# A change to a kernel

A Trainium2 kernel in raw Bass. Each change is traced through the code before it is run; then its result is given, and at the end why.

## The inputs

From the reference program:

~~~python
kernel_name = 'mk_gps_d1_gnn_r16_95bb1b'
~~~

The reference program's inputs, by name, type and shape:

~~~text
x: float32 [3125, 256]
src: int32 [100000]
dst: int32 [100000]
edge_attr_16: float32 [100000, 16]
L0_gnn_W_l: float32 [256, 256]
L0_gnn_b_l: float32 [256]
L0_gnn_W_r: float32 [256, 256]
L0_gnn_b_r: float32 [256]
L0_gnn_W_e: float32 [256, 16]
L0_gnn_att: float32 [4, 64]
L0_gnn_bias: float32 [256]
L0_mix_Wq: float32 [4, 256, 256]
L0_mix_Wk: float32 [4, 256, 256]
L0_mix_Wv: float32 [4, 256, 256]
L0_mix_Wo: float32 [4, 256, 256]
L0_mix_bo: float32 [4, 256]
L0_mix_ln1_g: float32 [4, 256]
L0_mix_ln1_b: float32 [4, 256]
L0_mix_W1: float32 [4, 256, 1024]
L0_mix_b1: float32 [4, 1024]
L0_mix_W2: float32 [4, 1024, 256]
L0_mix_b2: float32 [4, 256]
L0_mix_ln2_g: float32 [4, 256]
L0_mix_ln2_b: float32 [4, 256]
L0_ffn_Wr: float32 [256, 8]
L0_ffn_W1s: float32 [256, 1024]
L0_ffn_b1s: float32 [1024]
L0_ffn_W2s: float32 [1024, 256]
L0_ffn_b2s: float32 [256]
L0_ffn_W1p: float32 [8, 256, 1024]
L0_ffn_b1p: float32 [8, 1024]
L0_ffn_W2p: float32 [8, 1024, 256]
L0_ffn_b2p: float32 [8, 256]
~~~

## The kernel

This version passes the check below. Parts that the changes do not touch are left out, as marked.

~~~python
from contextlib import ExitStack
import numpy as np
import concourse.bass as bass
from concourse import mybir
F32 = mybir.dt.float32
I32 = mybir.dt.int32
U32 = mybir.dt.uint32
ALU = mybir.AluOpType
ACT = mybir.ActivationFunctionType
AX = mybir.AxisListType
N, D = 3125, 256
P = 125
ROWS = (slice(0, 112), slice(112, P))
NT = N // P
GT = 5
NG = NT // GT
GN = GT * P
KC = D // 128
HALVES = ((0, 313), (313, 312))
DEPTH = 4
EXPERTS = 8
E, ED = 100000, 16
TE = 128
NTE = -(-E // TE)
# ... lines 25 to 56 left out
FF = 1024
FC = FF // 128
# ... lines 59 to 89 left out
def norm_rows(v, s, tag, n, src, dst, mv, rstd):
    v.wait_ge(s[tag + "_rstd"], n + 1)
    for j in range(GT):
        v.tensor_scalar(dst(j), src(j), mv[:, j, 0:1], rstd[:, j:j + 1],
                        ALU.subtract, ALU.mult).then_inc(s[tag + "_out"], 1)
# ... lines 95 to 108 left out
def normalised(v, s, tag, g, src, dst, mv, rstd):
    for t in range(g * GT, (g + 1) * GT):
        v.tensor_scalar(dst(t), src(t), mv[:, t, 0:1], rstd[:, t:t + 1], ALU.subtract, ALU.mult).then_inc(s[tag + "_out"], 1)
# ... lines 112 to 117 left out
def mixer(nc, s, XS, KK, ident, w, x, xn_d, sums_d, xx_d, ln1, scale0, HT, wide, kept, next_w, next_wr, next_b1, st):
    with ExitStack() as c:
        def sb(name, shape, dt=F32):
            return c.enter_context(nc.sbuf_tensor(name, shape, dt))
        def ps(name, shape):
            return c.enter_context(nc.psum_tensor(name, shape, F32))
# ... lines 124 to 160 left out
        pT = ps("m_pT", [128, 12, 128])
        pO = (pO0[:, 0:D], pT[:, 10:12, :].rearrange("p a b -> p (a b)"))
# ... lines 163 to 181 left out
        def _(sp):
# ... lines 183 to 210 left out
            for g in range(NG):
                tiles = slice(g * GT, (g + 1) * GT)
                sp.dma_start(KE[:, tiles, :], xx_d[:, tiles, :]).then_inc(s[f"m_whole{g}"], 16)
# ... lines 214 to 283 left out
        def _(pe):
# ... lines 285 to 353 left out
            def mlp_out(l, g, base, parity):
                out_rows(l, base, parity, lambda k, j: HID[:, k, j * P:(j + 1) * P], w2, FC,
                         T2(l, g + 1) + 1 if g < NG - 1 else PER_T * (l + 1) + FILL_LN1[1] + 1,
                         lambda k: pe.wait_ge(s["m_gelu"], FC * (NG * l + g) + k + 1 + 2))
            def hidden(l, g, chunks=range(FC)):
                for f in chunks:
                    b = 2 * (f % 2)
                    pe.wait_ge(s["m_gelu"], FC * (NG * l + g) + f + 1)
# ... lines 362 to 376 left out
            with pe.Fori(0, DEPTH) as l:
# ... lines 378 to 425 left out
                for m in range(KC):
                    pe.wait_ge(s["m_o_out"], PER_O * l + m + 1)
                    pe.matmul(pO[m], CT[:, m, :], wo[:, m, :], start=True, stop=True).then_inc(s["m_o_full"], 1)
# ... lines 429 to 445 left out
            pe.wait_ge(s["m_gelu"], FC * NG * DEPTH + 2)
# ... lines 447 to 456 left out
        def _(a):
            for t in range(2 * GT, 4 * GT):
                a.activation(KK[:, t, :], XS[:, t, :], ACT.Copy, scale=scale0[:, t:t + 1]).then_inc(s["m_first_out"], 1)
            with a.Fori(0, DEPTH) as l:
# ... lines 461 to 465 left out
                def q_exp(g):
                    a.wait_ge(s["m_qless"], NG * l + g + 1)
                    a.activation(queries(g), queries(g), ACT.Exp, scale=QK_SCALE).then_inc(s["m_qexp"], 1)
                def k_exp(g):
                    a.wait_ge(s["m_ksub"], NG * l + g + 1)
                    kg = KE[:, g * GT:(g + 1) * GT, :]
                    a.activation(kg, kg, ACT.Exp, scale=QK_SCALE).then_inc(s["m_kexp"], 1)
# ... lines 473 to 503 left out
                a.activation(MO[:, 1, :], pO[1], ACT.Copy, scale=rk[:, 1:2]).then_inc(s["m_o_out"], 1)
                a.wait_ge(s["m_ff_w"], 16 * FF_DMAS * l + 16 * FF_DMAS)
                with a.Fori(0, NG) as g:
                    a.wait_ge(s["m_o_full"], PER_O * l + 10 * g + 7)
                    for f in range(FC):
                        b = 2 * (f % 2)
                        a.wait_ge(s["m_hid"], FC * (NG * l + g) + f + 1)
# ... lines 511 to 521 left out
        def _(v):
# ... lines 523 to 538 left out
            def q_less(l, g):
                v.wait_ge(s["m_kq_act"], TILES * l + NT + g * GT + GT)
                v.tensor_reduce(qmax[:, :], by_heads(queries(g)), AX.X, ALU.max).then_inc(s["m_qmax"], 1)
                v.wait_ge(s["m_qmax"], NG * l + g + 1)
                v.tensor_tensor(by_heads(queries(g)), by_heads(queries(g)), qmax[:, :].unsqueeze(2).broadcast_to([P, GT * MH, MD]),
                                ALU.subtract).then_inc(s["m_qless"], 1)
# ... lines 545 to 564 left out
            def q_sum(l, g):
                v.wait_ge(s["m_qexp"], NG * l + g + 1)
                v.tensor_reduce(qsum[:, g, :], by_heads(queries(g)), AX.X, ALU.add).then_inc(s["m_qsum"], 1)
                v.wait_ge(s["m_qsum"], NG * l + g + 1)
                v.reciprocal(qrec[:, g, :], qsum[:, g, :]).then_inc(s["m_qrec"], 1)
# ... lines 570 to 576 left out
            def added(l, g, base, parity, tiles):
                for j in tiles:
                    v.wait_ge(s["m_o_full"], PER_O * l + base + j + 1)
                    x = row(XS, g, j)
                    v.tensor_tensor(x, x, pO[(j + parity) % 2][0:P, :], ALU.add).then_inc(s["m_o_out"], 1)
            def added_with_stats(l, g, base, parity, n):
                v.wait_ge(s["m_biased"], 2 * NG * l + n + 1)
                v.sem_inc(s["m_bias_seen"], 1)
                for j in range(GT + 1):
                    if j < GT:
                        added(l, g, base, parity, (j,))
                    if j:
                        v.wait_ge(s["m_o_out"], PER_O * l + base + j + 2)
                        v.sem_inc(s["m_ln_seen"], 1)
                        v.bn_stats(st[:, j - 1, :], row(XS, g, j - 1)).then_inc(s["m_ln_stats"], 1)
# ... lines 592 to 596 left out
            for g in range(2):
# ... lines 598 to 600 left out
                for j in range(GT):
                    t = g * GT + j
                    v.tensor_scalar(KK[:, t, :], XS[:, t, :], scale0[:, t:t + 1], None, ALU.mult).then_inc(s["m_ln_out"], 1)
# ... lines 604 to 610 left out
            def layer(l, last):
                def q_out(g):
                    out_transposed(PER_T * l + FILL_Q[g], group_cols(g))
                def k_less(g):
# ... lines 615 to 618 left out
                    v.tensor_tensor(kg, kg, pO0[0:P, 256:512].unsqueeze(1).broadcast_to([P, GT, D]), ALU.subtract).then_inc(s["m_ksub"], 1)
# ... lines 620 to 631 left out
                v.tensor_reduce(kcol[:, :], pO0[:, 0:D].rearrange("p (k n) -> p k n", k=KC)[:, :, 0:P], AX.X, ALU.max).then_inc(s["m_kcol"], 1)
# ... lines 633 to 660 left out
                v.reciprocal(rk[:, :], pO0[:, 0:KC]).then_inc(s["m_rk"], 1)
# ... lines 662 to 668 left out
                v.tensor_scalar(MO[:, 0, :], pO[0], rk[:, 0:1], None, ALU.mult).then_inc(s["m_o_out"], 1)
# ... lines 670 to 730 left out
def graph_attention(nc, s, zone, XS, ident, x, xn_d, g, sums_d, scratch, ln1, ln1_of, scale0):
    key_d, dl_d, eat_d, ea_d, xl_d, wl_d, tl_d, breaks_d, any_d = (scratch[n] for n in ("key", "dl", "eat", "ea", "xl", "wl", "tl", "breaks", "any"))
    by_head = lambda a: a.rearrange("p (h d) -> p h d", h=GH)
    with ExitStack() as keep:
        def kept(name, shape, dt=F32):
            return keep.enter_context(nc.sbuf_tensor(name, shape, dt))
# ... lines 737 to 743 left out
        with ExitStack() as c:
# ... lines 745 to 755 left out
            pT = c.enter_context(nc.psum_tensor("p_pT", [128, 12, 128], F32))
            pP = c.enter_context(nc.psum_tensor("p_pP", [128, 4, 512], F32))
            def sb(name, shape, dt=F32):
                return c.enter_context(nc.sbuf_tensor(name, shape, dt))
# ... lines 760 to 801 left out
            def _(sp):
                def x_group(q):
                    for r in ROWS:
                        sp.dma_start(XS[r, q * GT:(q + 1) * GT, :], x[r, q * GT:(q + 1) * GT, :]).then_inc(s[f"p_x{q}"], 16)
# ... lines 806 to 854 left out
            def _(a):
                def x_group(q):
                    for r in ROWS:
                        a.dma_start(XS[r, q * GT:(q + 1) * GT, :], x[r, q * GT:(q + 1) * GT, :]).then_inc(s[f"p_x{q}"], 16)
# ... lines 859 to 864 left out
                def group_out(q):
# ... lines 866 to 870 left out
                    for r in ROWS:
                        a.dma_start(xn_d[r, q * GT:(q + 1) * GT, :], XS[r, q * GT:(q + 1) * GT, :]).then_inc(s["p_xn_d"], 16)
# ... lines 873 to 989 left out
            def _(v):
                chain = s["i_chain"]
                done = [0]
                def then(ins):
                    done[0] += 1
                    ins.then_inc(chain, 1)
                    v.wait_ge(chain, done[0])
# ... lines 997 to 1002 left out
                def x_stats(q):
                    v.wait_ge(s[f"p_x{q}"], 32)
                    for t in range(q * GT, (q + 1) * GT):
                        v.bn_stats(st[:, t, :], XS[:, t, :]).then_inc(s["p_ln_stats"], 1)
# ... lines 1007 to 1080 left out
                def between(w):
# ... lines 1082 to 1087 left out
                    elif w == CASTS + 2:
                        v.wait_ge(s["i_next"], 1)
                        v.wait_ge(s["i_base"], 1)
                        v.tensor_tensor(dl[:, :, :], dst_f[:, :, :], base[:, :].unsqueeze(2).broadcast_to([128, CH, TE]), ALU.subtract).then_inc(s["i_dl"], 1)
# ... lines 1092 to 1111 left out
                    elif FLAGS + 4 <= w < FLAGS + 6:
                        n = w - FLAGS - 4
                        v.wait_ge(s["i_breaks"], n + 1)
                        v.tensor_reduce(anyb[:, n, :], beside[n], AX.X, ALU.min).then_inc(s["i_any"], 1)
# ... lines 1116 to 1121 left out
        with ExitStack() as mid:
            ACC = mid.enter_context(nc.sbuf_tensor("g_acc", [WN, NW, MW], F32))
            with ExitStack() as c:
                def sb(name, shape, dt=F32):
                    return c.enter_context(nc.sbuf_tensor(name, shape, dt))
# ... lines 1127 to 1190 left out
                def _(sp):
# ... lines 1192 to 1219 left out
                    def slot(i, base, t):
# ... lines 1221 to 1251 left out
                def _(p):
                    p.iota(node[:, :], pattern=[[0, 1]], base=0, channel_multiplier=1, allow_small_or_imprecise_dtypes=True).then_inc(s["a_const"], 1)
                    p.iota(nodes[:, :], pattern=[[1, WN]], base=0, channel_multiplier=0, allow_small_or_imprecise_dtypes=True).then_inc(s["a_const"], 1)
                    def slot(i, base, t):
# ... lines 1256 to 1278 left out
                def _(pe):
                    def slot(i, base, t):
# ... lines 1281 to 1362 left out
                def _(a):
                    def slot(i, base, t):
# ... lines 1365 to 1375 left out
                        elif tau == 4:
                            a.wait_ge(s["c_less"], n)
                            a.activation(fade[:, :], fade[:, :], ACT.Exp).then_inc(s["c_fade"], 1)
# ... lines 1379 to 1389 left out
                        if tau == 2:
                            a.wait_ge(s["c_diff"], n)
                            a.activation(PC[:, 0, :], FB[:, 1, :], ACT.Exp).then_inc(s["c_p"], 1)
                    a.wait_ge(s["a_opened"], 1)
                    rounds(a, slot)
                    tail(slot)
                @block.vector
                def _(v):
# ... lines 1398 to 1413 left out
                    def slot(i, base, t):
# ... lines 1415 to 1427 left out
                        if adding:
                            q = base + (t - ADD)
                            both = v.value_load(WP[0:1, (slice(q, q + 1) if isinstance(q, int) else bass.ds(q, 1))], min_val=0, max_val=1023)
# ... lines 1431 to 1461 left out
                        elif tau == 2:
                            v.wait_ge(s["c_max"], n)
                            v.tensor_tensor(FB[:, 1, :], scores, FB[:, 0, :], ALU.subtract).then_inc(s["c_diff"], 1)
                        elif tau == 3:
                            v.wait_ge(s["c_new"], n)
                            v.tensor_tensor(fade[:, :], by_item(ST[0:1, 1 - par, 0, 0:CP])[:, :, BI], pA[0:1, 0:GH], ALU.subtract).then_inc(s["c_step"], 1)
# ... lines 1468 to 1494 left out
                        if scoring:
                            wait(v, "a_gated1", base, t + 1)
                            i0 = IG * (t % BSTEPS)
                            v.tensor_reduce(AX_[:, t // BSTEPS, :, i0:i0 + IG].rearrange("p h i -> p i h"), R[:, :, :].rearrange("p i (h d) -> p i h d", h=GH),
                                            AX.X, ALU.add).then_inc(s["a_alpha"], 1)
                        if tau == 0:
                            v.wait_ge(s["c_rows"], n)
                            for d, way in enumerate((1, -1)):
# ... lines 1503 to 1509 left out
                    rounds(v, slot)
                    tail(slot)
            with ExitStack() as c:
                def sb(name, shape, dt=F32):
                    return c.enter_context(nc.sbuf_tensor(name, shape, dt))
# ... lines 1515 to 1543 left out
                def _(sp):
                    for n in range(4):
                        at = slice(n * NW // 4, (n + 1) * NW // 4)
                        sp.dma_start(XL[:, at, :], xl_d.rearrange("(w p) d -> p w d", p=WN)[:, at, :]).then_inc(s[f"e_xl{n}"], 16)
                    for k, v1 in enumerate(ln1_of):
                        sp.dma_start(ln1[:, k, :], v1).then_inc(s["e_ln1"], 16)
                    for q in range(NG):
                        sp.dma_start(XS[:, q * GT:(q + 1) * GT, :], xn_d[:, q * GT:(q + 1) * GT, :]).then_inc(s["e_xs"], 16)
                    for n in range(4):
                        at = slice(n * QUARTER, (n + 1) * QUARTER)
# ... lines 1554 to 1586 left out
                def _(a):
# ... lines 1588 to 1591 left out
                    def exps(n):
                        at = slice(n * HALF, (n + 1) * HALF)
                        a.wait_ge(s["e_less"], n + 1)
                        a.activation(e12[:, :, at, :], e12[:, :, at, :], ACT.Exp).then_inc(s["e_exp"], 1)
                    def own_rows(q):
                        for w in range(q * QUARTER, (q + 1) * QUARTER):
                            for h in range(GH):
                                part = slice(h * GW, h * GW + HD)
# ... lines 1600 to 1609 left out
                    for n in range(4):
                        at = slice(n * QUARTER, (n + 1) * QUARTER)
# ... lines 1612 to 1614 left out
                def _(v):
                    done = [0]
                    def then(ins):
                        done[0] += 1
                        ins.then_inc(s["e_chain"], 1)
                        v.wait_ge(s["e_chain"], done[0])
# ... lines 1621 to 1623 left out
                    then(v.reciprocal(deg1[:, :], deg1[:, :]))
# ... lines 1625 to 1631 left out
                    def pair_own(n):
                        v.wait_ge(s["e_gated"], n + 1)
                        v.tensor_reduce(two(own, n), two(EO, n).rearrange("p w (h d) -> p w h d", h=GH), AX.X, ALU.add).then_inc(s["e_owned"], 1)
                    def gates(n):
                        at = slice(n * HALF, (n + 1) * HALF)
                        v.wait_ge(s["e_owned"], (n + 1) * PAIRS_H)
                        then(v.tensor_tensor(m[:, at, :], cmax[:, at, :], own[:, at, :], ALU.max))
                        v.tensor_tensor(e12[:, 0, at, :], cmax[:, at, :], m[:, at, :], ALU.subtract)
                        v.tensor_tensor(e12[:, 1, at, :], own[:, at, :], m[:, at, :], ALU.subtract).then_inc(s["e_less"], 1)
                    def weights(n):
                        at = slice(n * HALF, (n + 1) * HALF)
# ... lines 1643 to 1646 left out
                        then(v.reciprocal(den[:, at, :], den[:, at, :]))
# ... lines 1648 to 1660 left out
                    def weighed(n):
                        at = slice(n * QUARTER, (n + 1) * QUARTER)
# ... lines 1663 to 1666 left out
                    def own_added(n):
                        at = slice(n * QUARTER, (n + 1) * QUARTER)
# ... lines 1669 to 1676 left out
UN = 2 * P
UNITS = -(-NT // 2)
FIRST = 4
BS = 256
HB = BS // 2
HALF_BLOCKS = (2 * N + EXPERTS * (HB - 1)) // HB
# ... lines 1683 to 1686 left out
THRS = -(-N // BS)
TOTAL = UNITS + BLOCKS
SHARED = EXPERTS
def experts(nc, s, XS, NR, ident, w, out, nr_d, y_d, HT, wide, kept, wr, b1, st):
    with ExitStack() as c:
        def sb(name, shape, dt=F32):
            return c.enter_context(nc.sbuf_tensor(name, shape, dt))
        def ps(name, shape):
            return c.enter_context(nc.psum_tensor(name, shape, F32))
        w2 = sb("f_w2", [128, (EXPERTS + 1) * FC, D])
# ... lines 1697 to 1699 left out
        HID = sb("f_hid", [128, 2, FC, BS])
# ... lines 1701 to 1708 left out
        spot = sb("f_spot", [P, HB])
# ... lines 1710 to 1721 left out
        rw = sb("f_rw", [P, NT, EXPERTS])
        rmax = sb("f_rmax", [P, NT])
        rsum = sb("f_rsum", [P, NT])
        rrec = rmax
        top = sb("f_top", [P, NT, 8])
        topi = sb("f_topi", [P, NT, 8], U32)
# ... lines 1728 to 1730 left out
        posi = topi[:, :, 0:2].rearrange("p t k -> p k t")
# ... lines 1732 to 1737 left out
        before = room[:, :].rearrange("p (b e) -> p b e", e=EXPERTS)
# ... lines 1739 to 1745 left out
        beyond = rw
# ... lines 1747 to 1757 left out
        pO = ps("f_pO", [128, 2, 512])
        pT = ps("f_pT", [128, 2, 512])
        Y1 = w2[0:P, 0:NT, :]
        pI = pT[:, 0, 256:256 + HALF_BLOCKS]
# ... lines 1762 to 1765 left out
            if not isinstance(b, int):
                return 16 * b + (32 if h == 0 else 16)
            return 16 * sum(len(tiles_in(a)) for a in range(h, b + 1, 2))
        block = c.enter_context(nc.Block())
        def last_turned(k, j):
            return pO[:, k, j * 128:j * 128 + P] if j < GT - 1 else pT[:, 1, k * 128:k * 128 + P]
        def unit_step(u):
# ... lines 1773 to 1778 stand in the diff
            for u in range(done, FIRST):
                unit(u)
            with eng.Fori(0, PAIRS // 2) as i:
                for h in range(2):
                    blk(2 * i + h, h)
            for b in range(PAIRS, BLOCKS):
                blk(b, b % 2)
            for u in range(FIRST, UNITS):
                unit(u)
        @block.sync
        def _(sp):
            def load(slot, W1, B1):
                sp.dma_start(w1[slot][:, :, :], chunked(W1)).then_inc(w1_sem[slot], 16)
                sp.dma_start(b1[:, slot, :], B1).then_inc(w1_sem[slot], 16)
            def free(G):
                sp.wait_ge(s["f_gelu"], FC * G - FC + 4)
                sp.sem_inc(s["f_seen"], 1)
            def load_b2(b, h):
                e = sp.value_load(table[0:1, 0, (slice(b, b + 1) if isinstance(b, int) else bass.ds(b, 1))], min_val=0, max_val=EXPERTS - 1)
                sp.wait_ge(s["f_drained"], 2 * (FIRST + b))
# ... lines 1799 to 1801 left out
            sp.dma_start(w2[:, SHARED * FC:, :], chunked(w["W2s"])).then_inc(s["f_w2s"], 16)
            for e in range(EXPERTS):
                sp.dma_start(w2[:, e * FC:(e + 1) * FC, :], chunked(w["W2p"][e])).then_inc(s["f_w2p"], 16)
            sp.wait_ge(s["f_table"], 1)
            def load_w1(b, h):
                e = sp.value_load(table[0:1, 0, (slice(b, b + 1) if isinstance(b, int) else bass.ds(b, 1))], min_val=0, max_val=EXPERTS - 1)
                free(FIRST + b)
# ... lines 1809 to 1816 left out
            free(FIRST + BLOCKS)
# ... lines 1818 to 1822 left out
            for g in range(NG):
                tiles = slice(g * GT, (g + 1) * GT)
                for k, to in enumerate((NR, Y1)):
                    for r in ROWS:
                        sp.dma_start(to[r, tiles, :], back[k, r, tiles, :]).then_inc(s[f"f_mine{g}"], 16)
            rows = out.rearrange("(t p) d -> p t d", p=P)
            def store(tiles):
                for r in ROWS:
                    sp.dma_start(rows[r, tiles, :], XS[r, tiles, :]).then_inc(s["f_stored"], 16)
            for g in range(NG):
                sp.wait_ge(s["f_done"], 2 * GT * (g + 1))
                store(slice(g * GT, (g + 1) * GT - (g == NG - 1)))
            sp.wait_ge(s["f_drained"], 2 * unit_step(UNITS - 1) + 3)
            store(slice(NT - 1, NT))
            sp.wait_ge(s["f_stored"], 32 * (NG + 1))
        @block.gpsimd
        def _(p):
# ... lines 1840 to 1846 left out
            p.iota(thr[:, :, :], pattern=[[HB, 2], [BS, THRS]], base=0, channel_multiplier=0,
# ... lines 1848 to 1854 left out
            p.iota(spot[:, :], pattern=[[1, HB]], base=0, channel_multiplier=0, allow_small_or_imprecise_dtypes=True).then_inc(s["f_const"], 1)
            p.iota(tile0[:, :], pattern=[[HB, HALF_BLOCKS]], base=0, channel_multiplier=0, allow_small_or_imprecise_dtypes=True).then_inc(s["f_const"], 1)
            p.iota(mine[:, :, :], pattern=[[N, 2], [1, NT]], base=1, channel_multiplier=NT, allow_small_or_imprecise_dtypes=True).then_inc(s["f_const"], 1)
            p.iota(nobody, pattern=[[HB, HALF_BLOCKS]], base=2 * N + 1, channel_multiplier=1, allow_small_or_imprecise_dtypes=True).then_inc(s["f_const"], 1)
# ... lines 1859 to 1864 left out
            def fetch(b, h):
                p.wait_ge(s["f_xgt"], b + 1)
                for r, c in enumerate(tiles_in(b)):
                    p.indirect_dma_start(out=XG[:, h, r, :], out_offset=None, in_=rows_of,
                                         in_offset=bass.IndirectOffsetOnAxis(ap=get[:, c:c + 1], axis=0)).then_inc(s[f"f_xg{h}"], 16)
            def store(b, h):
                for r, c in enumerate(tiles_in(b)):
                    p.wait_ge(s["f_drained"], 2 * (FIRST + b) + (4 if single(b) else 3 + r))
# ... lines 1873 to 1876 left out
            for b in range(BLOCKS):
                if b + 3 < BLOCKS:
                    fetch(b + 3, 1 - b % 2)
                store(b, b % 2)
            for h in range(2):
                p.wait_ge(s[f"f_y{h}"], landed(BLOCKS - 2 + h, h))
        @block.tensor
        def _(pe):
# ... lines 1885 to 1891 stand in the diff
                for f in chunks:
                    pe.wait_ge(s["f_gelu"], FC * G + f + 1)
                    for k in range(KC):
                        ins = pe.matmul(pH[:, f % 4, 0:n], w1[slot][:, k, f * 128:(f + 1) * 128], x(k),
                                        start=(k == 0), stop=(k == KC - 1))
                    ins.then_inc(s["f_hid"], 1)
            def hidden_unit(u, slot, chunks=range(FC)):
                at, n = u * UN, P * len(tiles_of(u))
                hidden(unit_step(u), slot, n, lambda k: HT[:, k, at:at + n], chunks)
            def hidden_block(b, h):
# ... lines 1902 to 1906 left out
                n = HB if single(b) else BS
                hidden(FIRST + b, h, n, lambda k: XGT[:, h, k, 0:n])
            def rows(G, hid, tiles, m, second, count=1):
                pe.wait_ge(s["f_gelu"], FC * G + FC + 4)
                for j in tiles:
                    pe.wait_ge(s["f_drained"], 2 * G + j + 1)
                    for f in range(FC):
                        ins = pe.matmul(pO[0:m, j, 0:D], HID[:, hid, f, j * m:(j + 1) * m], second(f), start=(f == 0), stop=(f == FC - 1))
                    ins.then_inc(s["f_rows"], count)
            def rows_unit(u, tiles=None):
                rows(unit_step(u), unit_step(u) % 2, tiles or range(len(tiles_of(u))), P, lambda f: w2[:, SHARED * FC + f, :])
            def rows_block(b, h):
                e8 = pe.value_load(table[0:1, 1, (slice(b, b + 1) if isinstance(b, int) else bass.ds(b, 1))],
                                   min_val=0, max_val=(EXPERTS - 1) * FC)
                rows(FIRST + b, h, range(1 if single(b) else 2), 128, lambda f: w2[:, bass.ds(e8 + f, 1), :].rearrange("p a d -> p (a d)"),
                     2 if single(b) else 1)
            def turn(b, h):
                pe.wait_ge(s["f_xgt"], b + 1)
                pe.wait_ge(s[f"f_xg{h}"], landed(b, h))
                for k in range(KC):
                    for r in range(1 if single(b) else 2):
                        ins = pe.transpose(pT[:, h, (2 * k + r) * 128:(2 * k + r + 1) * 128],
                                           XG[:, h, r, k * 128:(k + 1) * 128], ident[:, :])
# ... lines 1930 to 1965 stand in the diff
            rows_unit(2)
            pe.wait_ge(s["f_table"], 1)
            turn(0, 0)
            rows_unit(FIRST - 1)
            pe.wait_ge(s["f_w2p"], 16 * EXPERTS)
            hidden_block(0, 0)
            turn(1, 1)
# ... lines 1973 to 1985 left out
            hidden_unit(FIRST, 0)
            rows_block(BLOCKS - 1, 1)
            for u in range(FIRST + 1, UNITS):
                hidden_unit(u, 0)
                rows_unit(u - 1)
            rows_unit(UNITS - 1)
        @block.scalar
# ... lines 1993 to 2002 stand in the diff
                G = unit_step(u)
                gelus(G, 1 if u < FIRST else 0, G % 2, P * len(tiles_of(u)))
            unit(0)
# ... lines 2006 to 2014 stand in the diff
            def then(ins):
                done[0] += 1
                ins.then_inc(s["f_chain"], 1)
                v.wait_ge(s["f_chain"], done[0])
            v.sem_inc(s["f_gelu"], 4)
            v.sem_inc(s["f_drained"], 2)
            v.sem_inc(s["f_xgt"], 2)
            v.sem_inc(s["f_ln_stats"], GT)
            norm_scales(v, s, "f_ln", 0, st, mv, ve)
            norm_rows(v, s, "f_ln", 0, lambda j: row(XS, NG - 1, j), lambda j: row(NR, NG - 1, j), mv, rstd)
            of_last = HT[:, :, (NG - 1) * GN:].rearrange("p k (j q) -> p k j q", j=GT)
            v.wait_ge(s["f_t_full"], KC * GT)
# ... lines 2027 to 2048 stand in the diff
            lanes = lane[:, :].unsqueeze(1).broadcast_to([P, NT, EXPERTS])
            for n in range(2):
                ins = v.tensor_tensor(pick[:, n, :, :], lanes, spread(topf[:, :, n]), ALU.is_equal)
            then(ins)
            v.tensor_tensor(mask[:, :, :], pick[:, 0, :, :], pick[:, 1, :, :], ALU.add).then_inc(s["f_mask"], 1)
# ... lines 2054 to 2059 stand in the diff
            then(v.tensor_copy(tot[:, :, :], counted(1)))
            for e in range(EXPERTS):
                ins = v.tensor_tensor_scan(upto[:, :, e], zero[0:P, 0:NT], tot[:, :, e], 0.0, ALU.add, ALU.add)
            then(ins)
            then(v.tensor_tensor(over[:, :, :, :], upto[:, NT - 1, :].unsqueeze(1).unsqueeze(3).broadcast_to([P, 2, EXPERTS, THRS]),
                                 thr[:, :, :].unsqueeze(2).broadcast_to([P, 2, EXPERTS, THRS]), ALU.is_gt))
            then(v.tensor_reduce(nb[:, :, :], over[:, :, :, :], AX.X, ALU.add))
            v.tensor_tensor(rank[:, :, :], upto[:, :, :], tot[:, :, :], ALU.subtract)
            v.tensor_scalar(limit[:, :], nb[:, 1, :], float(BS), None, ALU.mult)
            v.tensor_tensor(odd[:, :], nb[:, 0, :], nb[:, 1, :], ALU.subtract)
# ... lines 2070 to 2072 left out
            v.tensor_tensor(base[:, :], nbi[:, :], nb[:, 1, :], ALU.subtract)
            then(v.tensor_tensor_scan(oddi[:, :], zero[0:P, 0:EXPERTS], odd[:, :], 0.0, ALU.add, ALU.add))
            v.tensor_scalar(spill[:, :], spill[:, :], 0.0, None, ALU.max)
            v.tensor_scalar(base[:, :], base[:, :], float(BS), None, ALU.mult)
            then(v.tensor_tensor(jump[:, :], oddi[:, :], odd[:, :], ALU.subtract))
# ... lines 2078 to 2080 left out
            then(v.tensor_scalar(jump[:, :], jump[:, :], float(HB), None, ALU.mult))
            v.tensor_tensor(rank[:, :, :], rank[:, :, :], base[:, :].unsqueeze(1).broadcast_to([P, NT, EXPERTS]), ALU.add)
            then(v.tensor_tensor(jump[:, :], jump[:, :], limit[:, :], ALU.subtract))
# ... lines 2084 to 2088 left out
            then(v.tensor_reduce(pos[:, :, :], pick[:, :, :, :], AX.X, ALU.add))
            then(v.tensor_copy(posi[:, :, :], pos[:, :, :]))
            then(v.tensor_scalar(posi[:, :, :], posi[:, :, :], HB - 1, None, ALU.bitwise_and))
            then(v.tensor_copy(in_tile[:, :, :], posi[:, :, :]))
            v.tensor_tensor(first[:, :, :], pos[:, :, :], in_tile[:, :, :], ALU.subtract)
            then(v.tensor_tensor(before[:, :, :], nbi[:, :].unsqueeze(1).broadcast_to([P, BLOCKS, EXPERTS]),
                                 bnum[:, :].unsqueeze(2).broadcast_to([P, BLOCKS, EXPERTS]), ALU.is_le))
            v.tensor_scalar(left[:, :], jnum[:, :], spill[:, 0:1], None, ALU.subtract)
            then(v.tensor_reduce(eb[:, 0, :], before[:, :, :], AX.X, ALU.add))
            then(v.tensor_tensor(odd_before[:, :, :], oddi[:, :].unsqueeze(1).broadcast_to([P, SINGLES, EXPERTS]),
                                 left[:, :].unsqueeze(2).broadcast_to([P, SINGLES, EXPERTS]), ALU.is_le))
            then(v.tensor_reduce(eo[:, :], odd_before[:, :, :], AX.X, ALU.add))
            v.tensor_scalar(left[:, :], left[:, :], 0.0, None, ALU.is_ge)
            then(v.tensor_tensor(eo[:, :], eo[:, :], eb[:, 0, PAIRS:BLOCKS], ALU.subtract))
            then(v.tensor_tensor(eo[:, :], eo[:, :], left[:, :], ALU.mult))
            then(v.tensor_tensor(eb[:, 0, PAIRS:BLOCKS], eb[:, 0, PAIRS:BLOCKS], eo[:, :], ALU.add))
            then(v.tensor_scalar(eb[:, 0, :], eb[:, 0, :], float(EXPERTS - 1), None, ALU.min))
            then(v.tensor_scalar(eb[:, 1, :], eb[:, 0, :], float(FC), None, ALU.mult))
            v.tensor_copy(table[:, :, :], eb[:, :, :]).then_inc(s["f_table"], 1)
            def onehots(k):
                tiles = lambda a, n: a[:, k, :].unsqueeze(2).broadcast_to([P, NT, n])
                now = at_tile[:, k, :, :]
# ... lines 2111 to 2124 stand in the diff
            onehots(1)
            v.wait_ge(s["f_drained"], 6)
            v.wait_ge(s["f_b2s"], 16)
            then(v.tensor_tensor(XS[:, :, :], XS[:, :, :], b2s[:, :].unsqueeze(1).broadcast_to([P, NT, D]), ALU.add))
            v.wait_ge(s["f_whose"], 2)
            then(v.tensor_copy(whose[:, :], pI))
            then(v.scalar_tensor_tensor(out=nobody, in0=whose[:, :], scalar=0.0, in1=nobody, op0=ALU.is_equal, op1=ALU.mult))
            then(v.tensor_tensor(nobody, nobody, whose[:, :], ALU.add))
# ... lines 2133 to 2137 left out
            def xgt(b, h):
                v.wait_ge(s["f_turned"], b + 1)
                v.wait_ge(s["f_hid"], FC * (FIRST + b - 1))
                if single(b):
                    ins = v.tensor_copy(XGT[:, h, :, 0:HB], pT[:, h, :].rearrange("p (k n) -> p k n", k=KC)[:, :, 0:HB])
                else:
                    ins = v.tensor_copy(XGT[:, h, :, :].rearrange("p k n -> p (k n)"), pT[:, h, :])
                ins.then_inc(s["f_xgt"], 1)
            def block_rows(b, h):
# ... lines 2147 to 2149 left out
                for j in range(1 if single(b) else 2):
                    v.wait_ge(s["f_rows"], 2 * (FIRST + b) + (2 if single(b) else j + 1))
                    v.tensor_tensor(Y[:, h, j, :], pO[:, j, 0:D], b2[:, h, :], ALU.add).then_inc(s["f_drained"], 2 if single(b) else 1)
            for u in range(2, FIRST - 1):
                unit_rows(u)
            xgt(0, 0)
            unit_rows(FIRST - 1)
# ... lines 2157 to 2170 left out
            def combine(g):
                v.wait_ge(s[f"f_mine{g}"], 64)
                for k, rows in enumerate((NR, Y1)):
                    for t in range(g * GT, (g + 1) * GT):
                        v.scalar_tensor_tensor(out=XS[:, t, :], in0=rows[:, t, :], scalar=gate[:, k, t:t + 1], in1=XS[:, t, :],
                                               op0=ALU.mult, op1=ALU.add).then_inc(s["f_done"], 1)
                    v.wait_ge(s["f_done"], GT * (2 * g + k + 1))
            after = {8: (0, 1), 9: (2,), 10: (3,), 11: (4,)}
            for u in range(FIRST, UNITS):
                unit_rows(u)
                if u in after:
                    v.wait_ge(s["f_drained"], 2 * unit_step(u) + len(tiles_of(u)) + 2)
                    for g in after[u]:
                        combine(g)
def gps_layer(nc, a, out):
    with ExitStack() as c:
        zone = c.enter_context(nc.sbuf_tensor("XS", [128, NT * D], F32))
        XS = zone[0:P, :].rearrange("p (t d) -> p t d", d=D)
# ... lines 2189 to 2196 left out
        nr_d, y_d = dram("nr_d", (P, NT, D)), dram("y_d", (2 * N + 1 + HALF_BLOCKS * HB, D))
# ... lines 2198 to 2211 left out
        graph_attention(nc, s, zone, XS, ident, a["x"], xn_d, part("gnn_"), sums_d, scratch, ln1, (a["mix_ln1_g"][0], a["mix_ln1_b"][0]), scale0)
# ... lines 2213 to 2216 left out
        wr = c.enter_context(nc.sbuf_tensor("f_wr", [128, KC, EXPERTS], F32))
        b1 = c.enter_context(nc.sbuf_tensor("f_b1", [128, 2, FC], F32))
# ... lines 2219 to 2221 left out
        mixer(nc, s, XS, normed, ident, part("mix_"), a["x"], xn_d, sums_d, xx_d, ln1, scale0, turned, wide, kept, part("ffn_"), wr, b1, stats)
        f = Names(nc)
        experts(nc, f, XS, normed, ident, part("ffn_"), out, nr_d, y_d, turned, wide, kept, wr, b1, stats)
        f.give_back(s, kept)
def laid_out(inputs):
    a = {n: np.asarray(v) for n, v in inputs.items()}
    tiles = NTE + 1
    spare = tiles * TE - E
    ea = np.pad(a["edge_attr_16"], ((0, spare), (0, 0))).reshape(tiles, TE, ED)
    src = np.pad(a["src"], (0, spare)).reshape(tiles, TE)
    dst = np.pad(a["dst"], (0, spare), constant_values=NOWHERE).reshape(tiles, TE)
    d = {"x": a["x"].reshape(NT, P, D).transpose(1, 0, 2), "gnn_src": src, "gnn_dst": dst, "gnn_dstT": dst.T, "gnn_ea": ea.reshape(tiles, -1),
         "gnn_eaT": ea.transpose(0, 2, 1).reshape(tiles, -1)}
# ... lines 2235 to 2265 left out
~~~

## The check

Each version is built for the chip and then run in the instruction-level simulator with its race detector on. The run must end, and the outputs must be finite and agree with the reference within bounds. A version can fail by a data race, a semaphore race, a deadlock, NaN or inf, wrong values, a read of memory that it has not written, or a refusal by the build. The simulator fills memory that was never written with NaN and refuses most reads of bytes that still belong to an earlier tile.

## Change 1, to the kernel above

~~~diff
--- before.py
+++ after.py
@@ -1773,6 +1773,10 @@
             return u if u < FIRST else u + BLOCKS
         def tiles_of(u):
             return range(2 * u, min(2 * u + 2, NT))
+        CHOSEN = (slice(0, (NG - 1) * GT), slice((NG - 1) * GT, NT))
+        def logits_of(tiles):
+            bank = 0 if tiles.stop <= CHOSEN[0].stop else 1
+            return pT[0:P, bank, bank * 256 + tiles.start * EXPERTS:bank * 256 + tiles.stop * EXPERTS]
         def single(b):
             return isinstance(b, int) and b >= PAIRS
         def steps(eng, unit, blk, done=0):
@@ -1885,7 +1889,7 @@
             def logits(tiles):
                 for t in tiles:
                     for k in range(KC):
-                        ins = pe.matmul(pT[0:P, 0, t * EXPERTS:(t + 1) * EXPERTS], HT[:, k, t * P:(t + 1) * P], wr[:, k, :],
+                        ins = pe.matmul(logits_of(slice(t, t + 1)), HT[:, k, t * P:(t + 1) * P], wr[:, k, :],
                                         start=(k == 0), stop=(k == KC - 1))
                 return ins
             def hidden(G, slot, n, x, chunks=range(FC)):
@@ -1930,36 +1934,48 @@
                 ins.then_inc(s["f_turned"], 1)
             pe.wait_ge(w1_sem[1], 32)
             pe.wait_ge(kept["f_small"], 16)
-            for f in range(FC // 2):
+            turns_at, done = 5, 0
+            for f in range(turns_at):
                 hidden_unit(0, 1, (f,))
-                logits(range(3 * f, 3 * f + 3))
+                logits(range(done, done + 2 - f % 2))
+                done += 2 - f % 2
             pe.wait_ge(s["f_ln_out"], GT)
             for k in range(KC):
                 for j in range(GT):
                     pe.transpose(last_turned(k, j), NR[:, GT * (NG - 1) + j, k * 128:(k + 1) * 128],
                                  ident[0:P, 0:P]).then_inc(s["f_t_full"], 1)
+            for f in range(turns_at, FC):
+                hidden_unit(0, 1, (f,))
+                logits(range(done, done + 2 - f % 2))
+                done += 2 - f % 2
+            for f in range(FC // 2):
+                hidden_unit(1, 1, (f,))
+                ins = logits(range(done, done + 2))
+                done += 2
+            ins.then_inc(s["f_logits"], 1)
+            pe.wait_ge(s["f_t_out"], KC + 1)
             for f in range(FC // 2, FC):
-                hidden_unit(0, 1, (f,))
-                logits(range(2 * f + 4, 2 * f + 6))
-            pe.wait_ge(s["f_t_out"], KC + 1)
-            logits(range((NG - 1) * GT, NT)).then_inc(s["f_logits"], 1)
-            hidden_unit(1, 1)
+                hidden_unit(1, 1, (f,))
+                now = 1 + (f == FC - 1)
+                ins = logits(range(done, done + now))
+                done += now
+            ins.then_inc(s["f_logits"], 1)
             pe.wait_ge(s["f_w2s"], 16)
-            rows_unit(0, (0,))
+            rows_unit(0)
+            hidden_unit(2, 1, (0, 1))
             pe.wait_ge(s["f_mask"], 1)
             pe.wait_ge(s["f_const"], 12)
             picked_of = mask[:, :, :].rearrange("p t e -> p (t e)")
             for n, m in enumerate((lower, ones)):
                 ins = pe.matmul(pT[0:P, 1, n * NT * EXPERTS:(n + 1) * NT * EXPERTS], m[:, :], picked_of, start=True, stop=True)
             ins.then_inc(s["f_counts"], 1)
-            rows_unit(0, (1,))
+            hidden_unit(2, 1, range(2, FC))
+            rows_unit(1)
             def whose_places(k):
                 pe.wait_ge(s["f_onehots"], 2 * k + 2)
                 for t in range(NT):
                     ins = pe.matmul(pI, at_spot[:, k, t, :], at_tile[:, k, t, :], start=(k == 0 and t == 0), stop=(k == 1 and t == NT - 1))
                 ins.then_inc(s["f_whose"], 1)
-            hidden_unit(2, 1)
-            rows_unit(1)
             hidden_unit(3, 1)
             whose_places(0)
             whose_places(1)
@@ -1993,10 +2009,10 @@
         def _(a):
             for r in ROWS:
                 a.dma_start(nr_d[r, 0:(NG - 1) * GT, :], NR[r, 0:(NG - 1) * GT, :]).then_inc(s["f_nr_d"], 16)
-            def gelus(G, slot, hid, n):
+            def gelus(G, slot, hid, n, chunks=range(FC)):
                 if not (isinstance(G, int) and G < 2):
                     a.wait_ge(s["f_rows"], 2 * G - 2)
-                for f in range(FC):
+                for f in chunks:
                     a.wait_ge(s["f_hid"], FC * G + f + 1)
                     a.activation(HID[:, hid, f, 0:n], pH[:, f % 4, 0:n], ACT.Gelu, bias=b1[:, slot, f:f + 1]).then_inc(s["f_gelu"], 1)
             def unit(u):
@@ -2006,9 +2022,11 @@
             a.wait_ge(s["f_ln_out"], GT)
             for r in ROWS:
                 a.dma_start(nr_d[r, (NG - 1) * GT:, :], NR[r, (NG - 1) * GT:, :]).then_inc(s["f_nr_d"], 16)
-            a.wait_ge(s["f_lsub"], 1)
-            a.activation(rw[:, :, :], rw[:, :, :], ACT.Exp).then_inc(s["f_rexp"], 1)
-            steps(a, unit, lambda b, h: gelus(FIRST + b, h, h, HB if single(b) else BS), 1)
+            for n, tiles in enumerate(CHOSEN):
+                gelus(1, 1, 1, UN, range(n * FC // 2, (n + 1) * FC // 2))
+                a.wait_ge(s["f_lsub"], n + 1)
+                a.activation(rw[:, tiles, :], rw[:, tiles, :], ACT.Exp).then_inc(s["f_rexp"], 1)
+            steps(a, unit, lambda b, h: gelus(FIRST + b, h, h, HB if single(b) else BS), 2)
         @block.vector
         def _(v):
             done = [0]
@@ -2027,22 +2045,41 @@
             for k in range(KC):
                 v.tensor_copy(of_last[:, k, 0:GT - 1, :], pO[:, k, :].rearrange("p (j q) -> p j q", q=128)[:, :, 0:P]).then_inc(s["f_t_out"], 1)
             v.tensor_copy(of_last[:, :, GT - 1, :], pT[:, 1, 0:KC * 128].rearrange("p (k q) -> p k q", k=KC)[:, :, 0:P]).then_inc(s["f_t_out"], 1)
+            def unit_rows(u):
+                G = unit_step(u)
+                if u == UNITS - 1:
+                    v.wait_ge(s["f_done"], 2 * NT)
+                for j, t in enumerate(tiles_of(u)):
+                    v.wait_ge(s["f_rows"], 2 * G + j + 1)
+                    v.tensor_tensor(XS[:, t, :], XS[:, t, :], pO[0:P, j, 0:D], ALU.add).then_inc(s["f_drained"], 1)
             def spread(x):
                 return x.unsqueeze(2).broadcast_to([P, NT, EXPERTS])
-            v.wait_ge(s["f_logits"], 1)
-            logits = pT[0:P, 0, 0:NT * EXPERTS].rearrange("p (t e) -> p t e", t=NT)
-            then(v.tensor_reduce(rmax[:, :], logits, AX.X, ALU.max))
-            v.tensor_tensor(rw[:, :, :], logits, spread(rmax[:, :]), ALU.subtract).then_inc(s["f_lsub"], 1)
-            v.wait_ge(s["f_rexp"], 1)
-            then(v.tensor_reduce(rsum[:, :], rw[:, :, :], AX.X, ALU.add))
-            then(v.reciprocal(rrec[:, :], rsum[:, :]))
-            then(v.tensor_tensor(rw[:, :, :], rw[:, :, :], spread(rrec[:, :]), ALU.mult))
-            for t in range(NT):
-                ins = v.max(top[:, t, :], rw[:, t, :])
-            then(ins)
-            for t in range(NT):
-                ins = v.max_index(topi[:, t, :], top[:, t, :], rw[:, t, :])
-            then(ins)
+            logits = lambda at: logits_of(at).rearrange("p (t e) -> p t e", e=EXPERTS)
+            spread_part = lambda x, at: x[:, at].unsqueeze(2).broadcast_to([P, at.stop - at.start, EXPERTS])
+            def less_max(n):
+                at = CHOSEN[n]
+                v.wait_ge(s["f_logits"], n + 1)
+                then(v.tensor_reduce(rmax[:, at], logits(at), AX.X, ALU.max))
+                v.tensor_tensor(rw[:, at, :], logits(at), spread_part(rmax, at), ALU.subtract).then_inc(s["f_lsub"], 1)
+            def shares(n):
+                at = CHOSEN[n]
+                v.wait_ge(s["f_rexp"], n + 1)
+                then(v.tensor_reduce(rsum[:, at], rw[:, at, :], AX.X, ALU.add))
+                then(v.reciprocal(rrec[:, at], rsum[:, at]))
+                then(v.tensor_tensor(rw[:, at, :], rw[:, at, :], spread_part(rrec, at), ALU.mult))
+                for t in range(at.start, at.stop):
+                    ins = v.max(top[:, t, :], rw[:, t, :])
+                then(ins)
+            def indices(n):
+                for t in range(CHOSEN[n].start, CHOSEN[n].stop):
+                    ins = v.max_index(topi[:, t, :], top[:, t, :], rw[:, t, :])
+                return ins
+            less_max(0)
+            shares(0)
+            less_max(1)
+            indices(0)
+            shares(1)
+            then(indices(1))
             v.tensor_tensor(rsum[:, :], top[:, :, 0], top[:, :, 1], ALU.add)
             then(v.tensor_copy(topf[:, :, :], topi[:, :, :]))
             v.wait_ge(s["f_const"], 12)
@@ -2054,6 +2091,7 @@
             then(v.reciprocal(rrec[:, :], rsum[:, :]))
             for n in range(2):
                 v.tensor_tensor(gate[:, n, :], top[:, :, n], rrec[:, :], ALU.mult)
+            unit_rows(0)
             v.wait_ge(s["f_counts"], 1)
             size = NT * EXPERTS
             counted = lambda n: pT[0:P, 1, n * size:(n + 1) * size].rearrange("p (t e) -> p t e", t=NT)
@@ -2111,14 +2149,6 @@
                 then(v.tensor_tensor(now, tile0[:, :].unsqueeze(1).broadcast_to([P, NT, HALF_BLOCKS]), tiles(first, HALF_BLOCKS), ALU.is_equal))
                 v.tensor_tensor(now, now, tiles(mine, HALF_BLOCKS), ALU.mult).then_inc(s["f_onehots"], 1)
                 v.tensor_tensor(at_spot[:, k, :, :], spot[:, :].unsqueeze(1).broadcast_to([P, NT, HB]), tiles(in_tile, HB), ALU.is_equal).then_inc(s["f_onehots"], 1)
-            def unit_rows(u):
-                G = unit_step(u)
-                if u == UNITS - 1:
-                    v.wait_ge(s["f_done"], 2 * NT)
-                for j, t in enumerate(tiles_of(u)):
-                    v.wait_ge(s["f_rows"], 2 * G + j + 1)
-                    v.tensor_tensor(XS[:, t, :], XS[:, t, :], pO[0:P, j, 0:D], ALU.add).then_inc(s["f_drained"], 1)
-            unit_rows(0)
             v.wait_ge(s["f_nr_d"], 64)
             onehots(0)
             unit_rows(1)
~~~

### Trace

1. Hunks in order.
- The helpers add `CHOSEN` = slices 0:20 and 20:25, and `logits_of`, which picks pT bank 0 or pT bank 1 with a 256 column offset.
- The PE `logits` now writes through `logits_of`.
- The PE schedule is rewritten. Hidden chunks of units 0, 1 and 2 interleave with logits, the transposes move after f=4, `f_logits` is incremented twice, and the rows of units 0 and 1 move.
- `gelus` takes a chunk range, and ScalarE runs unit 1's gelus in two halves around two Exp parts of `rw`. `steps` starts at 2.
- VectorE splits the router into `less_max`, `shares` and `indices`. `unit_rows` is defined earlier.
- `unit_rows(0)` moves before the `f_counts` wait.

2. Constants: NT=25, GT=5, NG=5, FC=8, KC=2, P=125, EXPERTS=8, FIRST=4. `logits_of(slice(19,20))` has stop 20 ≤ 20, so bank 0, columns 152:160. `slice(20,21)` gives bank 1, columns 256+160=416 to 424. The last tile is 448:456. VectorE asks `logits_of(slice(0,20))` = bank 0, 0:160, and `slice(20,25)` = bank 1, 416:456. Both views reshape to 20x8 and 5x8, the same bytes the PE writes, all inside 512.

3. Does the PE cover every tile once? f=0..4 takes 2,1,2,1,2 = 8. f=5,6,7 takes 1,2,1, so done=12. Unit 1's f=0..3 takes 2 each, so done=20, then `f_logits` 1. f=4..7 takes 1,1,1,2, so done=25, then `f_logits` 2. All 25 tiles are covered, and the first increment falls exactly at the end of CHOSEN[0].

4. Tiles 20 to 24 need HT of the last group. `pe.wait_ge(s["f_t_out"], KC + 1)` stands before them, and VectorE makes three increments (k=0, k=1, then j=4). The old code read tiles 0 to 19 before this wait too, so their source in HT is unchanged. The last of the three copies reads pT bank 1 columns 0:253, and no bank 1 logits are written before that same wait. Bank 1's bits are cleared by each tile's `start`, but each tile's two matmuls are adjacent, so no open group is broken.

5. Can the PE write a bank that VectorE reads? `less_max(0)` reads bank 0 after `f_logits` 1. The PE's later writes are pH, pT bank 1, pO, then bank 1 counts. Bank 0 is next written by `whose_places`, behind `f_onehots` 2. `less_max(1)` reads bank 1 after `f_logits` 2. The PE's next bank 1 write is the counts, behind `f_mask`. The mask comes after `shares(1)`, which waits `f_rexp` 2, which follows `f_lsub` 2, the completion of the last logits read. Banks stay apart. MATMULs complete in program order per the Trainium skill's TensorE page, so one increment covers the earlier tiles.

6. Hidden and gelu counts. `f_gelu` starts at 4. Unit 0's f=4 waits 5, met by gelu 0, and ScalarE runs `unit(0)` before its `f_ln_out` wait. Unit 0's f=7 waits 8. Unit 1's f=0..3 wait 9..12, all from unit 0. Unit 1's f=4 waits 13, the first gelu of `gelus(1, ..., range(0, 4))`, whose `f_hid` 9 is already given. f=7 waits 16, the fourth. That half does not wait on `f_lsub`.

7. Does the split create a cycle? ScalarE then waits `f_lsub` 1, which needs `f_logits` 1, given after unit 1's f=3. VectorE reaches `less_max(0)` after its copies, which need ten `f_t_full`. The PE gives those after f=4 and after `f_ln_out` 5, and VectorE produces `f_ln_out` first. `shares(0)` waits `f_rexp` 1, next on ScalarE. `less_max(1)` needs `f_logits` 2, needing gelu 16, already issued before the Exp. ScalarE's gelus 4..7 need `f_hid` 13..16, given. Then comes `f_lsub` 2 and `f_rexp` 2. The order closes without a loop.

8. The PE after `f_logits` 2: `rows_unit(0)` waits `f_gelu` 12 and `f_drained` 1 and 2, the initial 2. Its pO writes follow the `f_t_out` wait, so the transposed data has been copied out. `hidden_unit(2, 1, (0, 1))` waits 17 and 18, unit 1's gelus f=4 and 5, which stand behind the wait for `f_lsub` 1 and ahead of that for `f_lsub` 2. Then `f_mask`, whose VectorE chain waits for no later PE work.

9. VectorE after the mask: `unit_rows(0)` waits `f_rows` 1 and 2, given before the PE's `f_mask` wait. It raises `f_drained` to 4. The PE's chunks 2..7 of unit 2 wait 19..24. 21 is unit 2's gelu 0, for which ScalarE's `unit(2)` waits `f_rows` 2, present, guarding HID slot 0. `rows_unit(1)` waits `f_gelu` 20 and `f_drained` 3 and 4, met. `hidden_unit(3)` waits 25..32. 29 needs unit 3's gelu 0, which waits `f_rows` 4, given by `rows_unit(1)`. VectorE's later `unit_rows(1)` takes `f_drained` to 6, matching `v.wait_ge(s["f_drained"], 6)` before the XS bias add.

10. Is the earlier write to XS tiles 0 and 1 in someone's way? `norm_rows` reads XS only for group NG-1, tiles 20 to 24. The printed stores of XS come much later. The pO reads take bank j after `f_rows` j+1, while the PE may be filling the other bank. The next write to bank j waits for the drain. No clash shows.

11. ScalarE's direct gelu call against the old `unit(1)`: G=1, slot 1, hid 1, n=UN=250=P*2. It is identical, and the halves are range(0,4) and range(4,8) since `n * FC // 2` gives 0, 4, 8. `steps(..., 2)` then runs units 2 and 3. HID slot 1 is now written earlier. HID is its own `sb` allocation. Any alias would stand in left-out lines.

12. VectorE same-engine dependencies. `rmax[:, at]` is chained before the subtract. `rrec` is `rmax`, and the reciprocal overwrites part 0 only after `f_rexp` 1, which follows the subtract's completion. The `rw` multiply is chained before `v.max`, and the last `v.max` is chained before `indices`. The queue is strict FIFO, so the last one stands for the others. `indices(0)` carries no increment, but `then(indices(1))` is later on the same queue and precedes the `topf` copy. Meanwhile ScalarE's Exp touches `rw` tiles 20:25, and `indices(0)` reads tiles 0:20, so the bytes are disjoint. `topi`, `top` and `rsum` are filled for all 25 tiles before the full-width uses.

13. Removing the old `unit_rows(0)` after the table copy leaves `v.wait_ge(s["f_nr_d"], 64)` in place before `onehots(0)`. The two ScalarE DMA pairs give 4*16=64. The `onehots` inputs `first` and `in_tile` were chained earlier through several `then` calls, none of which lay in the moved block. Operands stay legal: Exp works in SBUF, reductions read one PSUM tensor, and matmul outputs are fp32 in one bank.

14. Weighing: no fault was met. The riskiest access is the second logits part in pT bank 1, shared with `last_turned` and the counts. It is closed on one side by `pe.wait_ge(s["f_t_out"], KC + 1)` and on the other by `pe.wait_ge(s["f_mask"], 1)`. The remaining doubt lies in aliases in left-out lines. The forecast is a pass.

Verdict before the run: it passes the check (chance of passing: 90 in 100).

### Result

The version passed the check. It also gave the right result on a Trainium2 chip.

## Why change 1 passed

A near version failed with a data race:

~~~text
PsumBankConflict: PSUM bank conflict (core 0): DVE READ(f_pT) and the earlier PE WRITE(f_pT) both use PSUM bank 6, partitions 0-31, and nothing orders them: the earlier instruction is PE instruction #5773 and engine DVE is only synchronized with PE instructions through #5765.
Prior Instruction I-10497 :  PE Matmult out=[dt.float32@f_pT_set+168:[[1024, 125], [1, 8]]] in=[dt.float32@f_wr_set+8:[[16, 128], [1, 8]], dt.float32@turned_set+5750:[[6250, 128], [1, 125]]] start_tensor_calc=False stop_tensor_calc=True tile_size=(128, 128) tile_position=(0, 0) 
[cut]
~~~

From that version to this one:

~~~diff
--- before.py
+++ after.py
@@ -1775,4 +1775,7 @@
             return range(2 * u, min(2 * u + 2, NT))
         CHOSEN = (slice(0, (NG - 1) * GT), slice((NG - 1) * GT, NT))
+        def logits_of(tiles):
+            bank = 0 if tiles.stop <= CHOSEN[0].stop else 1
+            return pT[0:P, bank, bank * 256 + tiles.start * EXPERTS:bank * 256 + tiles.stop * EXPERTS]
         def single(b):
             return isinstance(b, int) and b >= PAIRS
@@ -1887,5 +1890,5 @@
                 for t in tiles:
                     for k in range(KC):
-                        ins = pe.matmul(pT[0:P, 0, t * EXPERTS:(t + 1) * EXPERTS], HT[:, k, t * P:(t + 1) * P], wr[:, k, :],
+                        ins = pe.matmul(logits_of(slice(t, t + 1)), HT[:, k, t * P:(t + 1) * P], wr[:, k, :],
                                         start=(k == 0), stop=(k == KC - 1))
                 return ins
@@ -2052,11 +2055,11 @@
             def spread(x):
                 return x.unsqueeze(2).broadcast_to([P, NT, EXPERTS])
-            logits = pT[0:P, 0, 0:NT * EXPERTS].rearrange("p (t e) -> p t e", t=NT)
+            logits = lambda at: logits_of(at).rearrange("p (t e) -> p t e", e=EXPERTS)
             spread_part = lambda x, at: x[:, at].unsqueeze(2).broadcast_to([P, at.stop - at.start, EXPERTS])
             def less_max(n):
                 at = CHOSEN[n]
                 v.wait_ge(s["f_logits"], n + 1)
-                then(v.tensor_reduce(rmax[:, at], logits[:, at, :], AX.X, ALU.max))
-                v.tensor_tensor(rw[:, at, :], logits[:, at, :], spread_part(rmax, at), ALU.subtract).then_inc(s["f_lsub"], 1)
+                then(v.tensor_reduce(rmax[:, at], logits(at), AX.X, ALU.max))
+                v.tensor_tensor(rw[:, at, :], logits(at), spread_part(rmax, at), ALU.subtract).then_inc(s["f_lsub"], 1)
             def shares(n):
                 at = CHOSEN[n]
~~~

The risk is splitting the router in two. After the first `f_logits` increment, VectorE's `less_max(0)` reads logits of tiles 0:20 while the PE goes on writing logits of tiles 20:25 between chunks of unit 1. `bank = 0 if tiles.stop <= CHOSEN[0].stop else 1` keeps the two apart: tiles 0:20 lie in pT bank 0, columns 0:160; tiles 20:25 in pT bank 1, columns 416:456.

The near version had the same split but wrote every tile to `pT[0:P, 0, t * EXPERTS:(t + 1) * EXPERTS]`. Its message names a PE write at `f_pT_set+168`, and 168/8 is tile 21; the operand offsets 5750 = 3125 + 21*125 and `f_wr_set+8` give k=1. The order known to DVE ends at #5765. Tile 21's last matmul is #5773, eight matmuls past tile 19's if only matmuls are numbered. The DVE read is one of `less_max(0)`'s two, because `less_max(1)` waits for `f_logits` 2, which comes after tile 21.

Disjoint columns do not help. The PSUM page states that two engines on one bank and quadrant collide at any address, and the message applies that rule.

Bank 1 is safe too: `pe.wait_ge(s["f_t_out"], KC + 1)` precedes its logits, `f_logits` 2 precedes `less_max(1)`, and `f_mask` precedes the counts.

The trace in hindsight. The forecast was right. Step 5 decided it: it followed bank 0 after `f_logits` 1 and found the PE writing only pH, pT bank 1 and pO until `f_onehots` 2, which is exactly the pair that the near version got wrong. Step 2 gave the banks and columns. Step 14 ranked bank 1 as the riskiest access, while the near run points at bank 0. One phrase of step 1 is wrong: only the chunks of units 0 and 1 interleave with logits, while the chunks of unit 2 stand around the counts matmuls, as step 8 has it. Recounted: 8, 12, 20 and 25 tiles; `f_gelu` 13, 16, 17 and 21; `f_drained` 4 and 6; `f_nr_d` 64. Step 11's doubt about HID aliases rested on left-out lines, and the pass settles it for the simulator; the chip run gave right values.

To carry over. When a result in PSUM is split so that VectorE reads the first part while the PE still writes the second, check that the parts lie in different banks, not merely in different columns, and check what else uses the second bank before and after.
